# A change to a kernel

A Trainium2 kernel in raw Bass. Each change is traced through the code before it is run; then its result is given, and at the end why.

## The inputs

From the reference program:

~~~python
kernel_name = 'mk_conv_preact_d2_conv_nchw128_r2_985831'
~~~

The reference program's inputs, by name, type and shape:

~~~text
x: float32 [16, 64, 64, 64]
L0_conv_w_in: float32 [128, 64]
L0_conv_b_in: float32 [128]
L0_conv_kg_w1: float32 [128, 128]
L0_conv_kg_b1: float32 [128]
L0_conv_kg_w2: float32 [1152, 128]
L0_conv_kg_b2: float32 [1152]
L0_conv_w_out: float32 [64, 128]
L0_conv_b_out: float32 [64]
L1_conv_w_off: float32 [18, 64, 3, 3]
L1_conv_b_off: float32 [18]
L1_conv_w_mask: float32 [9, 64, 3, 3]
L1_conv_b_mask: float32 [9]
L1_conv_w_def: float32 [64, 64, 3, 3]
L1_conv_w_1x1: float32 [64, 91, 1, 1]
L1_conv_b_1x1: float32 [64]
L1_conv_bn_gamma: float32 [64]
L1_conv_bn_beta: float32 [64]
L1_conv_bn_mean: float32 [64]
L1_conv_bn_var: float32 [64]
~~~

## The kernel

This version passes the check below. Parts that the changes do not touch are left out, as marked.

~~~python
from contextlib import ExitStack
import concourse.bass as bass
from concourse import mybir
F32 = mybir.dt.float32
I32 = mybir.dt.int32
ALU = mybir.AluOpType
ACT = mybir.ActivationFunctionType
B, C, H, W = 16, 64, 64, 64
HID = 2 * C
PIX = H * W
KK = 9
CH = 512
NCH = PIX // CH
ROWS = CH // W
TILES = CH // 128
NT = PIX // 128
PW = W + 2
TR = H + 1
REC = 2 * C
OM = 41
MROW = 32
EPS = 1e-5
CONV_STEPS = KK
MISH_STEPS = 3
PLAN_FIRST = ((3, "hidden"), (4, "convolve 0"), (5, "convolve 1"), (6, "convolve 2"), (7, "mish"), (KK, "project"))
PLAN_BLOCK0 = ((1, "residual"), (2, "finish"), (3, "convolve 0"), (4, "convolve 1"), (5, "convolve 2"), (6, "mish"), (8, "project"))
PLAN_NORM = ((1, "residual"), (2, "finish"), (2, "group_mean"), (3, "group_var"), (4, "normalise 0"), (5, "normalise 1"),
             (6, "last_row"), (6, "stage 0"), (7, "to_table 0"), (8, "offsets 0"), (KK, "offsets 1"))
PLAN_PREPARE = (
    ((1, "to_pixels 0"), (1, "stage 1"), (2, "finish"), (2, "to_table 1"), (3, "offsets 2"), (4, "offsets 3"),
     (5, "to_pixels 1"), (5, "stage 2"), (6, "to_table 2"), (7, "offsets 4"), (8, "offsets 5"), (KK, "to_pixels 2"), (KK, "stage 3")),
    ((1, "to_table 3"), (2, "finish"), (2, "offsets 6"), (3, "offsets 7"), (4, "to_pixels 3"),
     (6, "points 0"), (7, "points 1"), (8, "points 2")),
    ((2, "finish"),),
)
def group(b, g, plan, sample, steps):
    done = 0
    for units, step in plan:
        if units > done:
            sample(b, g, done, units)
            done = units
        name, _, number = step.partition(" ")
        if name in steps:
            steps[name](b, g, int(number or 0))
    if done < KK:
        sample(b, g, done, KK)
GN_STEPS = 5
MATH_STEPS = 17
REC_SLOT = 32 * NCH // 2
def build(nc, ins, out):
    table = nc.dram_tensor("patch_table", (2 * TR, PW, REC), F32).ap()
# ... lines 52 to 54 left out
    with ExitStack() as ctx:
        def sb(name, shape, dt=F32):
            return ctx.enter_context(nc.sbuf_tensor(name, shape, dt))
        def ps(name):
            return ctx.enter_context(nc.psum_tensor(name, [128, CH], F32))
        def sem(name):
            return ctx.enter_context(nc.semaphore(name))
# ... lines 62 to 64 left out
        pair2 = sb("pair2", [128, 128])
        grid = sb("grid", [128, NT, 2 * KK])
        base = sb("base", [128, B])
        w_in = sb("w_in", [C, HID])
        w_out = sb("w_out", [HID, 2 * C])
        kg_w1 = sb("kg_w1", [HID, HID])
        w_om = sb("w_om", [128, 6, OM])
# ... lines 72 to 88 left out
        dev0 = sb("dev0", [128, B])
# ... lines 90 to 92 left out
        kern = sb("kern", [128, KK, B])
        xb = sb("xb", [128, 2, PIX])
        xh = sb("xh", [128, PW, PW])
        n0 = sb("n0", [C, 2, CH])
        mr0 = sb("mr0", [128, 2])
        kb = sb("kb", [128, KK])
        yc = sb("yc", [128, 2, CH])
        uc = sb("uc", [128, 2, CH])
# ... lines 101 to 133 left out
        xh_ps = ps("xh_ps")
        yo_ps = ps("yo_ps")
        tr_ps = ps("tr_ps")
        om_ps = ps("om_ps")
        ms_ps = ps("ms_ps")
# ... lines 139 to 143 left out
        set_chain = sem("set_chain")
        set_dve, set_pe, set_act = sem("set_dve"), sem("set_pe"), sem("set_act")
        tick_pe, tick_act, tick_dve, tick_pool = sem("tick_pe"), sem("tick_act"), sem("tick_dve"), sem("tick_pool")
        x_in = sem("x_in")
        scal = sem("scal")
        n0_done, xh_mm, xh_done = sem("n0_done"), sem("xh_mm"), sem("xh_done")
        conv = sem("conv")
        clip, mished, exp_done = sem("clip"), sem("mished"), sem("exp_done")
# ... lines 152 to 154 left out
        np_done = sem("np_done")
        stg_done, tr_mm, rec_done = sem("stg_done"), sem("tr_mm"), sem("rec_done")
        rec_out = [sem("rec_out0"), sem("rec_out1")]
        last_stg, last_mm, last_rec, last_out = sem("last_stg"), sem("last_mm"), sem("last_rec"), sem("last_out")
        om_mm, om_act, om_done, cat_done = sem("om_mm"), sem("om_act"), sem("om_done"), sem("cat_done")
# ... lines 160 to 167 left out
        def held(eng, who, s, v):
            eng.wait_ge(s, v)
            eng.sem_inc(tick[who], 1)
        WEIGHTS = {
# ... lines 172 to 177 left out
        ALL_WEIGHTS = 16 * len(WEIGHTS)
        b_in, kg_b1, b_out = vec[:, 0:1], vec[:, 1:2], vec[:, 2:3]
        b_om, gamma, beta = vec[0:OM, 3:4], vec[0:C, 4:5], vec[0:C, 5:6]
        bn_mean, bn_var = vec[0:C, 6:7], vec[0:C, 7:8]
        def span(c):
            return bass.ds(c * CH, CH)
        def inner(buf, lo, hi, r0, c0):
            return buf[lo:hi, bass.ds(r0, ROWS), c0:c0 + W]
        block = ctx.enter_context(nc.Block())
        @block.sync
        def _(sp):
# ... lines 189 to 192 left out
            for i in range(4):
                for h in range(2):
                    sp.dma_start(xs[64 * h:64 * h + 64, i, :], x[i, :, h * PIX // 2:(h + 1) * PIX // 2]).then_inc(xs_in[i], 16)
            for name, tile in WEIGHTS.items():
                sp.dma_start(tile, ins[name]).then_inc(weights_in, 16)
            for i in range(4, B):
                sp.wait_ge(xs_read, i - 3)
                for h in range(2):
                    sp.dma_start(xs[64 * h:64 * h + 64, i % 4, :], x[i, :, h * PIX // 2:(h + 1) * PIX // 2]).then_inc(xs_in[i % 4], 16)
            sp.wait_ge(cleared, 6)
            zero_runs = table_rows.rearrange("(a p n) d -> a p (n d)", a=3, p=110)
            zeros = xh[:, :, :].rearrange("p a b -> p (a b)")[0:110, 0:zero_runs.shape[2]]
            for a in range(3):
                sp.dma_start(zero_runs[a], zeros).then_inc(border_out, 16)
            def load_x(n):
                for h in range(2):
                    sp.dma_start(xb[64 * h:64 * h + 64, n % 2, :], x[n, :, :] if isinstance(n, int) else x[bass.ds(n, 1), :, :].rearrange("o c p -> (o c) p")).then_inc(x_in, 16)
            def store_last(n):
                sp.wait_ge(last_rec, n + 1)
                sp.dma_start(table[bass.ds((n % 2) * TR + H, 1), 1:1 + W, :].rearrange("o x d -> (o x) d"), rec_l[:, :]).then_inc(last_out, 16)
            def store_chunks(n, s):
                for j in range(2):
                    c = s * 2 + j
                    sp.wait_ge(rec_done, n * NCH + s * 2 + (j + 2))
                    for r in range(2):
                        dst = table[bass.ds((n % 2) * TR + c * ROWS, ROWS), 1:1 + W, :].rearrange("(t r) x d -> r x t d", r=2)[r]
                        sp.dma_start(dst, rec[64 * r:64 * r + 64, j, :, :]).then_inc(rec_out[j], 16)
            def store_out(b, g):
                sp.wait_ge(oc_done, b * NCH + g + 2)
                dst = y[b, :, span(g)] if isinstance(b, int) else y[bass.ds(b, 1), :, span(g)].rearrange("o c p -> (o c) p")
                sp.dma_start(dst, oc[:, :]).then_inc(oc_out, 16)
            load_x(0)
            store_last(0)
            load_x(1)
            with sp.Fori(0, NCH // 2) as s:
                store_chunks(0, s)
            def image(b, more, load):
                with sp.Fori(0, 4) as g:
                    store_out(b, g)
                if more:
                    store_last(b + 1)
                    store_chunks(b + 1, 0)
                    store_chunks(b + 1, 1)
                store_out(b, 4)
                if more:
                    store_chunks(b + 1, 2)
                store_out(b, 5)
                if more:
                    store_chunks(b + 1, 3)
                store_out(b, 6)
                store_out(b, NCH - 1)
                if load:
                    load_x(b + 2)
            with sp.Fori(0, B - 2) as b:
                image(b, True, True)
            image(B - 2, True, False)
            image(B - 1, False, False)
            sp.wait_ge(oc_out, 16 * (B * NCH + 1))
            sp.wait_ge(rec_out[0], B * REC_SLOT + 32)
            sp.wait_ge(rec_out[1], B * REC_SLOT + 32)
            sp.wait_ge(last_out, 16 * (B + 1))
            sp.wait_ge(border_out, 48)
        @block.gpsimd
        def _(pool):
            pool.memset(xh[:, :, :], 0.0).then_inc(cleared, 1)
            pool.memset(np1[:, :, :], 0.0).then_inc(cleared, 1)
            pool.memset(cat[:, :, :], 0.0).then_inc(cleared, 1)
            pool.wait_ge(border_out, 48)
            pool.wait_ge(set_dve, 1)
            def image(b):
                held(pool, "pool", rec_out[0], b * REC_SLOT + (REC_SLOT + 32))
                held(pool, "pool", rec_out[1], b * REC_SLOT + (REC_SLOT + 32))
                held(pool, "pool", last_out, b * 16 + 32)
                with pool.Fori(0, NCH) as g:
                    for k in range(KK):
                        held(pool, "pool", ixu_done, (b * NCH + g) * KK + (k + 1))
                        for t in range(TILES):
                            pool.indirect_dma_start(gat[:, k, t * 2 * REC:(t + 1) * 2 * REC], None, table_rows,
                                                    bass.IndirectOffsetOnAxis(ixu[:, k, t:t + 1], 0)).then_inc(gathered[k], 16)
            with pool.Fori(0, B) as b:
                image(b)
        @block.tensor
        def _(pe):
            def setup(out_, lhsT, rhs, last=True):
                m = pe.matmul(out_, lhsT, rhs, start=True, stop=True)
                if last:
                    m.then_inc(set_pe, 1)
# ... lines 280 to 291 left out
            pe.wait_ge(set_dve, 2)
            setup(ms_ps[:, 2 * B:3 * B], pair4[:, :], sq0[:, :])
            pe.wait_ge(set_dve, 3)
            setup(ms_ps[:, 3 * B:4 * B], w_in[:, :], dev0[0:C, :])
            pe.wait_ge(set_dve, 4)
            setup(ms_ps[:, 4 * B:5 * B], kg_w1[:, :], pooled[:, :])
            pe.wait_ge(set_act, 2)
            for k in range(KK):
                setup(ms_ps[:, (5 + k) * B:(6 + k) * B], kg_w2[:, k, :], hcx[:, :], last=(k == KK - 1))
            pe.wait_ge(set_dve, 6)
            def hidden(n):
                held(pe, "pe", x1_done, n * NCH + 1)
                with pe.Fori(0, NCH // 2) as c:
                    for j in range(2):
                        q = n * NCH + c * 2 + j
                        pe.wait_ge(n0_done, q + 2)
                        held(pe, "pe", xh_done, q + 1)
                        pe.matmul((xh_ps, yo_ps)[j][:, :], w_in[:, :], n0[:, j, :], start=True, stop=True).then_inc(xh_mm, 1)
            def project(n, s):
                for j in range(2):
                    q = n * NCH + s * 2 + j
                    pe.wait_ge(mished, (n * NCH + s * 2) * MISH_STEPS + (2 * MISH_STEPS - 1 + j))
                    pe.wait_ge(x1_done, n * NCH + s * 2 + 1)
                    pe.matmul((xh_ps, yo_ps)[j][:, :], w_out[:, :], uc[:, j, :], start=True, stop=True).then_inc(yo_mm, 1)
            def group_mean(n):
                pe.wait_ge(gn_dve, n * GN_STEPS + 1)
                pe.matmul(ms_ps[:, 0:1], pair2[:, :], aggr1[:, 0:1], start=True, stop=True).then_inc(gn_pe, 1)
            def group_var(n):
                pe.wait_ge(gn_dve, n * GN_STEPS + 4)
                pe.matmul(ms_ps[:, 1:2], pair2[:, :], sq1[:, :], start=True, stop=True).then_inc(gn_pe, 1)
            def last_row(n):
                held(pe, "pe", last_stg, n + 1)
                pe.transpose(ms_ps[0:W, 128:128 + REC], stg_l[:, :], ident[:, :]).then_inc(last_mm, 1)
                held(pe, "pe", last_rec, n + 1)
            def to_table(n, s):
                q0 = n * NCH + s * 2
                for j in range(2):
                    pe.wait_ge(stg_done, q0 + (j + 1))
                    pe.wait_ge(rec_done, q0 + 1)
                    for t in range(TILES):
                        m = pe.transpose((tr_ps, xh_ps)[j][:, t * 128:(t + 1) * 128], stg[:, j, t * 128:(t + 1) * 128], ident[:, :])
                    m.then_inc(tr_mm, 1)
            def offsets(n, c, j):
                held(pe, "pe", om_act, n * NCH + c + 1)
                for i in range(6):
                    m = pe.matmul((om_ps, yo_ps)[j][0:OM, :], w_om[:, i, :], inner(np1, 0, 128, c * ROWS + 2 * (i // 3), i % 3),
                                  start=(i == 0), stop=(i == 5))
                m.then_inc(om_mm, 1)
            def to_pixels(n, s):
                held(pe, "pe", om_done, n * NCH + s * 2 + 2)
                held(pe, "pe", px_done, n * NCH + s * 2 + 1)
                for t in range(2 * TILES):
                    m = pe.transpose(ms_ps[:, t * OM:(t + 1) * OM], omc[:, t // TILES, t % TILES * 128:(t % TILES + 1) * 128], ident[0:OM, 0:OM])
                m.then_inc(px_mm, 2)
            def sample(b, g, lo=0, hi=KK):
                q = b * NCH + g
                u0 = q * KK
                if lo == 0:
                    held(pe, "pe", zs_done, q + 1)
                    held(pe, "pe", cat_done, (b + 1) * NCH)
                    pe.matmul(z_ps[0:C, :], w_cat[:, :], cat[:, b % 2, span(g)], start=True, stop=False)
                for k in range(lo, hi + (hi == KK)):
                    if k < KK:
                        pe.wait_ge(scaled, u0 + (k + 1))
                        pe.wait_ge(tap_done, u0 + (2 if k == 0 else k + 1))
                        for t in range(TILES):
                            for d in range(2):
                                o = t * 2 * REC + d * REC
                                m = pe.matmul(tap_ps[k % 2][:, t * 128:(t + 1) * 128], gat[:, k, o:o + REC],
                                              ident[:, :], start=(d == 0), stop=(d == 1), is_transpose=True)
                        m.then_inc(tap_mm, 1)
                    if k > 0:
                        pe.wait_ge(tap_done, u0 + (k + 2))
                        pe.matmul(z_ps[0:C, :], w_tap[:, k - 1, :], val[:, (k - 1) % 3, :],
                                  start=False, stop=(k == KK)).then_inc(z_mm, 1)
            hidden(0)
            with pe.Fori(0, NCH // 2) as s:
                project(0, s)
            group_mean(0)
# ... lines 371 to 374 left out
                offsets(0, s * 2, 0)
                offsets(0, s * 2 + 1, 1)
                to_pixels(0, s)
            def image(b, more):
                steps = {"hidden": lambda b, g, i: hidden(b + 1), "project": lambda b, g, i: project(b + 1, g),
                         "group_mean": lambda b, g, i: group_mean(b + 1), "group_var": lambda b, g, i: group_var(b + 1),
                         "last_row": lambda b, g, i: last_row(b + 1), "to_table": lambda b, g, i: to_table(b + 1, i),
                         "offsets": lambda b, g, i: offsets(b + 1, i, i % 2), "to_pixels": lambda b, g, i: to_pixels(b + 1, i)} if more else {}
                group(b, 0, PLAN_FIRST, sample, steps)
                with pe.Fori(1, 4) as g:
                    group(b, g, PLAN_BLOCK0, sample, steps)
                group(b, 4, PLAN_NORM, sample, steps)
                for i in range(3):
                    group(b, 5 + i, PLAN_PREPARE[i], sample, steps)
            with pe.Fori(0, B - 1) as b:
                image(b, True)
            image(B - 1, False)
        @block.scalar
        def _(act):
            act.sem_inc(xh_done, 2)
# ... lines 395 to 401 left out
            act.wait_ge(cleared, 6)
            act.activation(rstd0[:, :], ms_ps[:, 2 * B:3 * B], ACT.Sqrt, bias=eps_c[:, :]).then_inc(set_act, 1)
            act.wait_ge(set_pe, 5)
            act.activation(hcx[:, :], ms_ps[:, 4 * B:5 * B], ACT.Relu, bias=kg_b1).then_inc(set_act, 1)
            act.activation(bn_tmp[:, :], bn_var, ACT.Sqrt, bias=eps_c[0:C, :]).then_inc(set_act, 1)
            act.wait_ge(border_out, 48)
            act.wait_ge(set_dve, 6)
            def hidden(n):
                held(act, "act", conv, n * (NCH * CONV_STEPS) + 1)
                with act.Fori(0, NCH // 2) as c:
                    for j in range(2):
                        q = n * NCH + c * 2 + j
                        held(act, "act", xh_mm, q + 3)
                        act.activation(inner(xh, 0, 128, (c * 2 + j) * ROWS + 1, 1), (xh_ps, yo_ps)[j][:, :].rearrange("p (r w) -> p r w", r=ROWS),
                                       ACT.Identity, bias=b_in).then_inc(xh_done, 1)
            def mish(n, s):
                for j in range(2):
                    q = n * NCH + s * 2 + j
                    act.wait_ge(clip, q + 1)
                    act.activation(uc[:, j, :], uc[:, j, :], ACT.Exp).then_inc(exp_done, 1)
                for j in range(2):
                    act.wait_ge(mished, (n * NCH + s * 2) * MISH_STEPS + (1 + j))
                    act.activation(rc[:, j, :], uc[:, j, :], ACT.Ln, bias=two_c[:, :]).then_inc(ln_done, 1)
                for j in range(2):
                    act.wait_ge(ln_done, n * NCH + s * 2 + (j + 1))
                    act.activation(rc[:, j, :], rc[:, j, :], ACT.Exp, scale=-1.0).then_inc(inv_done, 1)
            def group_var(n):
                act.wait_ge(gn_pe, n * 2 + 2)
                act.activation(std1[:, :], ms_ps[:, 1:2], ACT.Sqrt, bias=eps_c[:, :]).then_inc(gn_act, 1)
            def last_row(n):
                act.wait_ge(np_done, n * 2 + 2)
                act.activation(stg_l[:, :], np1[:, H, 1:1 + W], ACT.Copy).then_inc(last_stg, 1)
                act.wait_ge(last_mm, n + 1)
                act.wait_ge(last_out, n * 16 + 16)
                act.activation(rec_l[:, :], ms_ps[0:W, 128:128 + REC], ACT.Copy).then_inc(last_rec, 1)
            def stage(n, s):
                for j in range(2):
                    held(act, "act", tr_mm, n * NCH + s * 2 + (j + 1))
                    act.activation(stg[:, j, :].rearrange("p (r w) -> p r w", r=ROWS), inner(np1, 0, 128, (s * 2 + j) * ROWS, 1), ACT.Copy).then_inc(stg_done, 1)
            def to_table(n, s):
                for j in range(2):
                    act.wait_ge(tr_mm, n * NCH + s * 2 + (j + 3))
                    act.wait_ge(rec_out[j], (n * (NCH // 2) + s) * 32 + 32)
                    act.activation(rec[:, j, :, :].rearrange("p t d -> p (t d)"), (tr_ps, xh_ps)[j][:, :], ACT.Copy).then_inc(rec_done, 1)
            def offsets(n, c, j):
                q = n * NCH + c
                bank = (om_ps, yo_ps)[j]
                act.wait_ge(om_mm, q + 1)
                act.wait_ge(px_mm, q + 1)
                act.activation(omc[0:MROW, j, :], bank[0:MROW, :], ACT.Identity, bias=b_om[0:MROW, :])
                act.activation(omc[MROW:OM, j, :], bank[MROW:OM, :], ACT.Tanh, bias=half_bom[MROW:OM, :], scale=0.5).then_inc(om_act, 1)
                act.wait_ge(om_act, q + 3)
                act.activation(omc[MROW:OM, j, :], omc[MROW:OM, j, :], ACT.Identity, bias=half_c[MROW:OM, :], scale=0.5).then_inc(om_done, 1)
            def to_pixels(n, s):
                q0 = n * NCH + s * 2
                held(act, "act", om_done, q0 + 2)
                act.activation(cat[0:OM, n % 2, bass.ds(s * (2 * CH), 2 * CH)], omc[:, :, :].rearrange("p j c -> p (j c)"), ACT.Copy).then_inc(cat_done, 2)
                held(act, "act", px_mm, q0 + 4)
                act.activation(px[:, bass.ds(s * (2 * TILES), 2 * TILES), :],
                               ms_ps[:, 0:2 * TILES * OM].rearrange("p (t o) -> p t o", o=OM), ACT.Copy).then_inc(px_done, 2)
            def sample(b, g, lo=0, hi=KK, indices=1):
                q = b * NCH + g
                u0 = q * KK
                if indices and lo == 0:
                    held(act, "act", math, (b + indices) * MATH_STEPS)
                for k in range(lo, hi):
                    act.wait_ge(tap_mm, u0 + (k + 1))
                    act.wait_ge(z_mm, u0 + (k + 1))
                    act.activation(val[:, k % 3, :], tap_ps[k % 2][:, :], ACT.Copy).then_inc(tap_done, 1)
                    if indices:
                        act.activation(ixu[:, k, :], idx[:, bass.ds((q + 1) % (2 * NCH), 1), k, :].rearrange("p o t -> p (o t)"), ACT.Copy).then_inc(ixu_done, 1)
                if hi < KK:
                    return
                act.wait_ge(z_mm, u0 + (KK + 3))
                act.wait_ge(oc_done, q + 1)
                act.activation(zs[:, :], z_ps[0:C, :], ACT.Identity, bias=bn_shift[:, :], scale=bn_scale[:, :]).then_inc(zs_done, 1)
                act.wait_ge(zs_done, q + 2)
                act.activation(th[:, :], zs[:, :], ACT.Tanh, scale=0.5).then_inc(th_done, 1)
            def sample_last(b, g, lo, hi):
                sample(b, g, lo, hi, 2)
            def sample_end(b, g, lo, hi):
                sample(b, g, lo, hi, 0)
            hidden(0)
            with act.Fori(0, NCH // 2) as s:
                mish(0, s)
            group_var(0)
            last_row(0)
            with act.Fori(0, NCH // 2) as s:
# ... lines 490 to 494 left out
            act.wait_ge(math, MATH_STEPS)
            for k in range(KK):
                act.activation(ixu[:, k, :], idx[:, 0, k, :], ACT.Copy).then_inc(ixu_done, 1)
            def image(b, more):
                steps = {"hidden": lambda b, g, i: hidden(b + 1), "mish": lambda b, g, i: mish(b + 1, g),
                         "group_var": lambda b, g, i: group_var(b + 1), "last_row": lambda b, g, i: last_row(b + 1),
                         "stage": lambda b, g, i: stage(b + 1, i), "to_table": lambda b, g, i: to_table(b + 1, i),
                         "offsets": lambda b, g, i: offsets(b + 1, i, i % 2), "to_pixels": lambda b, g, i: to_pixels(b + 1, i)} if more else {}
                group(b, 0, PLAN_FIRST, sample, steps)
                with act.Fori(1, 4) as g:
                    group(b, g, PLAN_BLOCK0, sample, steps)
                group(b, 4, PLAN_NORM, sample, steps)
                for i in range(3):
                    group(b, 5 + i, PLAN_PREPARE[i], (sample, sample, sample_last if more else sample_end)[i], steps)
            with act.Fori(0, B - 1) as b:
                image(b, True)
            image(B - 1, False)
        @block.vector
        def _(dve):
            dve.sem_inc(x1_done, 1)
# ... lines 515 to 522 left out
            def then(inst):
                step[0] += 1
                inst.then_inc(chain, 1)
                dve.wait_ge(chain, step[0])
# ... lines 527 to 564 left out
            then(dve.tensor_tensor(bn_shift[:, :], bn_shift[:, :], beta, ALU.add))
            then(dve.tensor_scalar(half_bom[:, :], b_om, 0.5, None, ALU.mult))
            dve.sem_inc(set_dve, 1)
            def hidden(n):
                held(dve, "dve", n0_done, n * NCH + 1)
                held(dve, "dve", conv, n * (NCH * CONV_STEPS) + 1)
                col = bass.ds(n, 1)
                dve.tensor_copy(mr0[:, 0:1], gmean0[:, col]).then_inc(scal, 1)
                dve.tensor_copy(mr0[:, 1:2], rstd0[:, col]).then_inc(scal, 1)
                dve.tensor_copy(kb[:, :], kern[:, :, col].rearrange("p k o -> p (k o)")).then_inc(scal, 1)
                held(dve, "dve", scal, n * 3 + 3)
                held(dve, "dve", x_in, n * 32 + 32)
                with dve.Fori(0, NCH // 2) as c:
                    for j in range(2):
                        q = n * NCH + c * 2 + j
                        held(dve, "dve", xh_mm, q + 1)
                        dve.tensor_scalar(n0[:, j, :], xb[0:C, n % 2, span(c * 2 + j)], mr0[0:C, 0:1], mr0[0:C, 1:2],
                                          ALU.subtract, ALU.mult).then_inc(n0_done, 1)
            def convolve(n, s, row):
                if row == 0:
                    held(dve, "dve", xh_done, n * NCH + (NCH + 2))
                q0 = n * NCH + s * 2
                for k in range(3 * row, 3 * row + 3):
                    for j in range(2):
                        acc = yc[:, j, :].rearrange("p (r w) -> p r w", r=ROWS)
                        src = inner(xh, 0, 128, (s * 2 + j) * ROWS + k // 3, k % 3)
                        if k == 0:
                            dve.tensor_scalar(acc, src, kb[:, 0:1], None, ALU.mult).then_inc(conv, 1)
                        else:
                            dve.wait_ge(conv, q0 * CONV_STEPS + (2 * k + j))
                            dve.scalar_tensor_tensor(acc, src, kb[:, k:k + 1], acc, ALU.mult, ALU.add).then_inc(conv, 1)
                if row < 2:
                    return
                for j in range(2):
                    dve.wait_ge(yo_mm, q0 + (j + 1))
                    dve.wait_ge(conv, q0 * CONV_STEPS + (2 * KK + j))
                    dve.tensor_scalar(uc[:, j, :], yc[:, j, :], 20.0, None, ALU.min).then_inc(clip, 1)
            def mish(n, s):
                q0 = n * NCH + s * 2
                m0 = q0 * MISH_STEPS
                for j in range(2):
                    u = uc[:, j, :]
                    dve.wait_ge(exp_done, q0 + (j + 1))
                    dve.scalar_tensor_tensor(u, u, 2.0, u, ALU.add, ALU.mult).then_inc(mished, 1)
                for j in range(2):
                    dve.wait_ge(mished, m0 + (1 + j))
                    dve.tensor_tensor(yc[:, j, :], uc[:, j, :], yc[:, j, :], ALU.mult).then_inc(mished, 1)
            def project(n, s):
                q0 = n * NCH + s * 2
                m0 = q0 * MISH_STEPS
                for j in range(2):
                    dve.wait_ge(inv_done, q0 + (j + 1))
                    dve.wait_ge(mished, m0 + (3 + j))
                    dve.tensor_tensor(uc[:, j, :], yc[:, j, :], rc[:, j, :], ALU.mult).then_inc(mished, 1)
            def residual(n, s):
                for j in range(2):
                    q = n * NCH + s * 2 + j
                    own = xb[:, n % 2, span(s * 2 + j)]
                    held(dve, "dve", yo_mm, q + 3)
                    dve.scalar_tensor_tensor(own, (xh_ps, yo_ps)[j][:, :], b_out, own, ALU.add, ALU.add).then_inc(x1_done, 1)
                    held(dve, "dve", x1_done, q + 2)
                    dve.bn_stats(stat1[:, bass.ds(s * 2 + j, 1), :].rearrange("p o s -> p (o s)"), own).then_inc(st_done, 1)
            def group_mean(n):
                held(dve, "dve", st_done, n * NCH + NCH)
                dve.bn_aggr(aggr1[:, :], stat1[:, :, :].rearrange("p c s -> p (c s)")).then_inc(gn_dve, 1)
            def group_var(n):
                dve.wait_ge(gn_pe, n * 2 + 1)
                dve.tensor_copy(gmean1[:, :], ms_ps[:, 0:1]).then_inc(gn_dve, 1)
                dve.tensor_tensor(dev1[:, :], aggr1[:, 0:1], ms_ps[:, 0:1], ALU.subtract).then_inc(gn_dve, 1)
                dve.wait_ge(gn_dve, n * GN_STEPS + 3)
                dve.scalar_tensor_tensor(sq1[:, :], dev1[:, :], dev1[:, :], aggr1[:, 1:2], ALU.mult, ALU.add).then_inc(gn_dve, 1)
            def normalise(n, half):
                if half == 0:
                    dve.wait_ge(gn_act, n + 1)
                    dve.reciprocal(rstd1[:, :], std1[:, :]).then_inc(gn_dve, 1)
                    held(dve, "dve", gn_dve, n * GN_STEPS + 5)
                lo, r0 = half * C, 1 - half
                dve.tensor_scalar(np1[lo:lo + C, r0:r0 + H, 1:1 + W],
                                  xb[lo:lo + C, n % 2, :].rearrange("p (r w) -> p r w", r=H),
                                  gmean1[lo:lo + C, :], rstd1[lo:lo + C, :], ALU.subtract, ALU.mult).then_inc(np_done, 1)
            def points(n, part):
                def then(i, inst):
                    inst.then_inc(math, 1)
                    held(dve, "dve", math, n * MATH_STEPS + i)
                slots = bass.ds((n % 2) * NCH, NCH)
                if part == 0:
                    held(dve, "dve", px_done, n * NCH + (NCH + 1))
                    then(1, dve.tensor_tensor(pt[:, :, :], px[:, :, 0:2 * KK], grid[:, :, :], ALU.add))
                    then(2, dve.tensor_scalar(pt[:, :, :], pt[:, :, :], -1.0, float(H), ALU.max, ALU.min))
                    then(3, dve.tensor_copy(ti[:, :, :], pt[:, :, :]))
                    then(4, dve.tensor_copy(fl[:, :, :], ti[:, :, :]))
                    then(5, dve.tensor_tensor(w0[:, :, :], fl[:, :, :], pt[:, :, :], ALU.is_gt))
                    then(6, dve.tensor_tensor(fl[:, :, :], fl[:, :, :], w0[:, :, :], ALU.subtract))
                if part == 1:
                    then(7, dve.tensor_scalar(fl[:, :, :], fl[:, :, :], float(H - 1), None, ALU.min))
                    then(8, dve.tensor_tensor(pt[:, :, :], pt[:, :, :], fl[:, :, :], ALU.subtract))
                    then(9, dve.tensor_scalar(w0[:, :, :], pt[:, :, :], -1.0, 1.0, ALU.mult, ALU.add))
                    then(10, dve.scalar_tensor_tensor(fl[:, :, 0:KK], fl[:, :, 0:KK], float(PW), fl[:, :, KK:2 * KK], ALU.mult, ALU.add))
                    then(11, dve.tensor_scalar(idx[:, slots, :, :].rearrange("p g k t -> p g t k"),
                                               fl[:, :, 0:KK].rearrange("p (g t) k -> p g t k", g=NCH),
                                               base[:, bass.ds(n, 1)], None, ALU.add))
                if part == 2:
                    then(12, dve.tensor_tensor(w0[:, :, 0:KK], w0[:, :, 0:KK], px[:, :, MROW:OM], ALU.mult))
                    then(13, dve.tensor_tensor(pt[:, :, 0:KK], pt[:, :, 0:KK], px[:, :, MROW:OM], ALU.mult))
                    wx, wy = (w0, pt), (w0, pt)
                    for d in range(4):
                        then(14 + d, dve.tensor_tensor(
                            wgt[:, slots, :, :, d].rearrange("p g k t -> p g t k"),
                            wx[d // 2][:, :, KK:2 * KK].rearrange("p (g t) k -> p g t k", g=NCH),
                            wy[d % 2][:, :, 0:KK].rearrange("p (g t) k -> p g t k", g=NCH), ALU.mult))
            def sample(b, g, lo=0, hi=KK):
                q = b * NCH + g
                if lo == 0:
                    held(dve, "dve", math, b * MATH_STEPS + MATH_STEPS)
                for k in range(lo, hi):
                    patch = gat[:, k, :].rearrange("p (n c) -> p n c", c=C)
                    wk = wgt[:, bass.ds(q % (2 * NCH), 1), k, :, :].rearrange("p o t d -> p (o t d)")
                    dve.wait_ge(gathered[k], q * (16 * TILES) + 16 * TILES)
                    dve.tensor_tensor(patch, patch, wk.unsqueeze(2).to_broadcast([128, TILES * 4, C]), ALU.mult).then_inc(scaled, 1)
            def finish(b, g):
                q = b * NCH + g
                dve.wait_ge(th_done, q + 1)
                dve.scalar_tensor_tensor(th[:, :], th[:, :], 1.0, zs[:, :], ALU.add, ALU.mult).then_inc(mul_done, 1)
                dve.wait_ge(mul_done, q + 1)
                held(dve, "dve", oc_out, q * 16 + 16)
                dve.scalar_tensor_tensor(oc[:, :], th[:, :], 0.5, xb[0:C, b % 2, span(g)], ALU.mult, ALU.add).then_inc(oc_done, 1)
            hidden(0)
            with dve.Fori(0, NCH // 2) as s:
                for row in range(3):
                    convolve(0, s, row)
# ... lines 695 to 700 left out
                normalise(0, half)
            for part in range(3):
                points(0, part)
            def image(b, more):
                steps = {"hidden": lambda b, g, i: hidden(b + 1), "convolve": lambda b, g, i: convolve(b + 1, g, i),
                         "mish": lambda b, g, i: mish(b + 1, g), "project": lambda b, g, i: project(b + 1, g),
                         "residual": lambda b, g, i: residual(b + 1, g - 1), "group_mean": lambda b, g, i: group_mean(b + 1),
                         "group_var": lambda b, g, i: group_var(b + 1), "normalise": lambda b, g, i: normalise(b + 1, i),
                         "points": lambda b, g, i: points(b + 1, i)} if more else {}
                steps["finish"] = lambda b, g, i: finish(b, g - 1)
                group(b, 0, PLAN_FIRST, sample, steps)
                with dve.Fori(1, 4) as g:
                    group(b, g, PLAN_BLOCK0, sample, steps)
                group(b, 4, PLAN_NORM, sample, steps)
                for i in range(3):
                    group(b, 5 + i, PLAN_PREPARE[i], sample, steps)
                finish(b, NCH - 1)
            with dve.Fori(0, B - 1) as b:
                image(b, True)
            image(B - 1, False)
def kernel(**inputs):
    import numpy as np
    import concourse.bacc as bacc
    from concourse.bass_utils import run_bass_kernel_spmd
    def get(name):
        return np.asarray(inputs[name])
    arrays = {"x": np.ascontiguousarray(get("x"))}
# ... lines 728 to 736 left out
    grid[:, :, KK:] = (p[:, None, None] % W - 1) + k[None, None, :] % 3
    arrays["grid"] = grid
    arrays["base"] = np.tile((np.arange(B) % 2 * (TR * PW) + PW + 1).astype(np.float32), (128, 1))
    arrays["w_in"] = np.ascontiguousarray(get("L0_conv_w_in").T)
    arrays["w_out"] = np.tile(get("L0_conv_w_out").T, (1, 2))
    arrays["kg_w1"] = np.ascontiguousarray(get("L0_conv_kg_w1").T)
    arrays["kg_w2"] = np.ascontiguousarray(get("L0_conv_kg_w2").reshape(HID, KK, HID).transpose(2, 1, 0))
# ... lines 744 to 751 left out
    arrays["w_def"] = np.ascontiguousarray(np.tile(get("L1_conv_w_def").reshape(C, C, KK).transpose(0, 2, 1), (1, 1, 2)))
# ... lines 753 to 771 left out
    ins = {n: nc.dram_tensor("in_" + n, a.shape, mybir.dt.from_np(a.dtype), kind="ExternalInput").ap()
           for n, a in arrays.items()}
    out = nc.dram_tensor("out_0", (B, C, H, W), F32, kind="ExternalOutput").ap()
# ... lines 775 to 778 left out
~~~

## The check

Each version is built for the chip and then run in the instruction-level simulator with its race detector on. The run must end, and the outputs must be finite and agree with the reference within bounds. A version can fail by a data race, a semaphore race, a deadlock, NaN or inf, wrong values, a read of memory that it has not written, or a refusal by the build. The simulator fills memory that was never written with NaN and refuses most reads of bytes that still belong to an earlier tile.

## Change 1, to the kernel above

~~~diff
--- before.py
+++ after.py
@@ -22,16 +22,16 @@
 EPS = 1e-5
 CONV_STEPS = KK
 MISH_STEPS = 3
-PLAN_FIRST = ((3, "hidden"), (4, "convolve 0"), (5, "convolve 1"), (6, "convolve 2"), (7, "mish"), (KK, "project"))
-PLAN_BLOCK0 = ((1, "residual"), (2, "finish"), (3, "convolve 0"), (4, "convolve 1"), (5, "convolve 2"), (6, "mish"), (8, "project"))
-PLAN_NORM = ((1, "residual"), (2, "finish"), (2, "group_mean"), (3, "group_var"), (4, "normalise 0"), (5, "normalise 1"),
-             (6, "last_row"), (6, "stage 0"), (7, "to_table 0"), (8, "offsets 0"), (KK, "offsets 1"))
+PLAN_FIRST = ((1, "convolve 0"), (2, "convolve 1"), (3, "convolve 2"), (3, "exp"), (5, "mish"), (7, "project"), (KK, "residual"))
+PLAN_BLOCK0 = ((1, "finish"),) + PLAN_FIRST
+PLAN_NORM = ((1, "finish"), (1, "group_mean"), (2, "group_var"), (3, "normalise 0"), (4, "normalise 1"),
+             (5, "last_row"), (5, "stage 0"), (6, "to_table 0"), (7, "offsets 0"), (8, "offsets 1"))
 PLAN_PREPARE = (
     ((1, "to_pixels 0"), (1, "stage 1"), (2, "finish"), (2, "to_table 1"), (3, "offsets 2"), (4, "offsets 3"),
      (5, "to_pixels 1"), (5, "stage 2"), (6, "to_table 2"), (7, "offsets 4"), (8, "offsets 5"), (KK, "to_pixels 2"), (KK, "stage 3")),
     ((1, "to_table 3"), (2, "finish"), (2, "offsets 6"), (3, "offsets 7"), (4, "to_pixels 3"),
      (6, "points 0"), (7, "points 1"), (8, "points 2")),
-    ((2, "finish"),),
+    ((1, "finish"), (3, "hidden 0"), (4, "hidden 1"), (5, "hidden 2"), (6, "hidden 3")),
 )
 def group(b, g, plan, sample, steps):
     done = 0
@@ -65,7 +65,7 @@
         pair2 = sb("pair2", [128, 128])
         grid = sb("grid", [128, NT, 2 * KK])
         base = sb("base", [128, B])
-        w_in = sb("w_in", [C, HID])
+        w_in = sb("w_in", [128, HID])
         w_out = sb("w_out", [HID, 2 * C])
         kg_w1 = sb("kg_w1", [HID, HID])
         w_om = sb("w_om", [128, 6, OM])
@@ -93,7 +93,7 @@
         kern = sb("kern", [128, KK, B])
         xb = sb("xb", [128, 2, PIX])
         xh = sb("xh", [128, PW, PW])
-        n0 = sb("n0", [C, 2, CH])
+        n0 = sb("n0", [128, 2, CH])
         mr0 = sb("mr0", [128, 2])
         kb = sb("kb", [128, KK])
         yc = sb("yc", [128, 2, CH])
@@ -144,7 +144,7 @@
         set_chain = sem("set_chain")
         set_dve, set_pe, set_act = sem("set_dve"), sem("set_pe"), sem("set_act")
         tick_pe, tick_act, tick_dve, tick_pool = sem("tick_pe"), sem("tick_act"), sem("tick_dve"), sem("tick_pool")
-        x_in = sem("x_in")
+        x_in = [sem("x_in_lower"), sem("x_in_upper")]
         scal = sem("scal")
         n0_done, xh_mm, xh_done = sem("n0_done"), sem("xh_mm"), sem("xh_done")
         conv = sem("conv")
@@ -204,9 +204,10 @@
             zeros = xh[:, :, :].rearrange("p a b -> p (a b)")[0:110, 0:zero_runs.shape[2]]
             for a in range(3):
                 sp.dma_start(zero_runs[a], zeros).then_inc(border_out, 16)
-            def load_x(n):
-                for h in range(2):
-                    sp.dma_start(xb[64 * h:64 * h + 64, n % 2, :], x[n, :, :] if isinstance(n, int) else x[bass.ds(n, 1), :, :].rearrange("o c p -> (o c) p")).then_inc(x_in, 16)
+            def load_x(n, h):
+                if not isinstance(n, int) or n > 0:
+                    sp.wait_ge(x_in[h], n * 16)
+                sp.dma_start(xb[C * h:C * h + C, n % 2, :], x[n, :, :] if isinstance(n, int) else x[bass.ds(n, 1), :, :].rearrange("o c p -> (o c) p")).then_inc(x_in[h], 16)
             def store_last(n):
                 sp.wait_ge(last_rec, n + 1)
                 sp.dma_start(table[bass.ds((n % 2) * TR + H, 1), 1:1 + W, :].rearrange("o x d -> (o x) d"), rec_l[:, :]).then_inc(last_out, 16)
@@ -221,12 +222,16 @@
                 sp.wait_ge(oc_done, b * NCH + g + 2)
                 dst = y[b, :, span(g)] if isinstance(b, int) else y[bass.ds(b, 1), :, span(g)].rearrange("o c p -> (o c) p")
                 sp.dma_start(dst, oc[:, :]).then_inc(oc_out, 16)
-            load_x(0)
+            for n in range(2):
+                load_x(n, 1)
+                load_x(n, 0)
             store_last(0)
-            load_x(1)
             with sp.Fori(0, NCH // 2) as s:
                 store_chunks(0, s)
             def image(b, more, load):
+                if load:
+                    sp.wait_ge(np_done, b * 2 + 2)
+                    load_x(b + 2, 1)
                 with sp.Fori(0, 4) as g:
                     store_out(b, g)
                 if more:
@@ -242,7 +247,7 @@
                 store_out(b, 6)
                 store_out(b, NCH - 1)
                 if load:
-                    load_x(b + 2)
+                    load_x(b + 2, 0)
             with sp.Fori(0, B - 2) as b:
                 image(b, True, True)
             image(B - 2, True, False)
@@ -292,21 +297,22 @@
             pe.wait_ge(set_dve, 2)
             setup(ms_ps[:, 2 * B:3 * B], pair4[:, :], sq0[:, :])
             pe.wait_ge(set_dve, 3)
-            setup(ms_ps[:, 3 * B:4 * B], w_in[:, :], dev0[0:C, :])
+            setup(ms_ps[:, 3 * B:4 * B], w_in[0:C, :], dev0[0:C, :])
             pe.wait_ge(set_dve, 4)
             setup(ms_ps[:, 4 * B:5 * B], kg_w1[:, :], pooled[:, :])
             pe.wait_ge(set_act, 2)
             for k in range(KK):
                 setup(ms_ps[:, (5 + k) * B:(6 + k) * B], kg_w2[:, k, :], hcx[:, :], last=(k == KK - 1))
             pe.wait_ge(set_dve, 6)
-            def hidden(n):
+            def hidden(n, s):
                 held(pe, "pe", x1_done, n * NCH + 1)
-                with pe.Fori(0, NCH // 2) as c:
-                    for j in range(2):
-                        q = n * NCH + c * 2 + j
-                        pe.wait_ge(n0_done, q + 2)
-                        held(pe, "pe", xh_done, q + 1)
-                        pe.matmul((xh_ps, yo_ps)[j][:, :], w_in[:, :], n0[:, j, :], start=True, stop=True).then_inc(xh_mm, 1)
+                held(pe, "pe", rec_done, n * NCH + 1)
+                held(pe, "pe", om_act, n * NCH + 2)
+                for j in range(2):
+                    q = n * NCH + s * 2 + j
+                    pe.wait_ge(n0_done, q + 2)
+                    held(pe, "pe", xh_done, q + 1)
+                    pe.matmul((xh_ps, yo_ps)[j][:, :], w_in[C:, :], n0[C:, j, :], start=True, stop=True).then_inc(xh_mm, 1)
             def project(n, s):
                 for j in range(2):
                     q = n * NCH + s * 2 + j
@@ -364,7 +370,8 @@
                         pe.wait_ge(tap_done, u0 + (k + 2))
                         pe.matmul(z_ps[0:C, :], w_tap[:, k - 1, :], val[:, (k - 1) % 3, :],
                                   start=False, stop=(k == KK)).then_inc(z_mm, 1)
-            hidden(0)
+            for s in range(NCH // 2):
+                hidden(0, s)
             with pe.Fori(0, NCH // 2) as s:
                 project(0, s)
             group_mean(0)
@@ -375,20 +382,25 @@
                 offsets(0, s * 2, 0)
                 offsets(0, s * 2 + 1, 1)
                 to_pixels(0, s)
-            def image(b, more):
-                steps = {"hidden": lambda b, g, i: hidden(b + 1), "project": lambda b, g, i: project(b + 1, g),
+            def image(b, more, further):
+                steps = {"project": lambda b, g, i: project(b + 1, g),
                          "group_mean": lambda b, g, i: group_mean(b + 1), "group_var": lambda b, g, i: group_var(b + 1),
                          "last_row": lambda b, g, i: last_row(b + 1), "to_table": lambda b, g, i: to_table(b + 1, i),
                          "offsets": lambda b, g, i: offsets(b + 1, i, i % 2), "to_pixels": lambda b, g, i: to_pixels(b + 1, i)} if more else {}
+                if further:
+                    steps["hidden"] = lambda b, g, i: hidden(b + 2, i)
                 group(b, 0, PLAN_FIRST, sample, steps)
                 with pe.Fori(1, 4) as g:
                     group(b, g, PLAN_BLOCK0, sample, steps)
                 group(b, 4, PLAN_NORM, sample, steps)
                 for i in range(3):
                     group(b, 5 + i, PLAN_PREPARE[i], sample, steps)
-            with pe.Fori(0, B - 1) as b:
-                image(b, True)
-            image(B - 1, False)
+            for s in range(NCH // 2):
+                hidden(1, s)
+            with pe.Fori(0, B - 2) as b:
+                image(b, True, True)
+            image(B - 2, True, False)
+            image(B - 1, False, False)
         @block.scalar
         def _(act):
             act.sem_inc(xh_done, 2)
@@ -406,19 +418,17 @@
             act.activation(bn_tmp[:, :], bn_var, ACT.Sqrt, bias=eps_c[0:C, :]).then_inc(set_act, 1)
             act.wait_ge(border_out, 48)
             act.wait_ge(set_dve, 6)
-            def hidden(n):
+            def hidden(n, s):
                 held(act, "act", conv, n * (NCH * CONV_STEPS) + 1)
-                with act.Fori(0, NCH // 2) as c:
-                    for j in range(2):
-                        q = n * NCH + c * 2 + j
-                        held(act, "act", xh_mm, q + 3)
-                        act.activation(inner(xh, 0, 128, (c * 2 + j) * ROWS + 1, 1), (xh_ps, yo_ps)[j][:, :].rearrange("p (r w) -> p r w", r=ROWS),
-                                       ACT.Identity, bias=b_in).then_inc(xh_done, 1)
+                for j in range(2):
+                    held(act, "act", xh_mm, n * NCH + s * 2 + (j + 3))
+                    act.activation(inner(xh, 0, 128, (s * 2 + j) * ROWS + 1, 1), (xh_ps, yo_ps)[j][:, :].rearrange("p (r w) -> p r w", r=ROWS),
+                                   ACT.Identity, bias=b_in).then_inc(xh_done, 1)
+            def exp(n, s):
+                for j in range(2):
+                    act.wait_ge(clip, n * NCH + s * 2 + (j + 1))
+                    act.activation(uc[:, j, :], uc[:, j, :], ACT.Exp).then_inc(exp_done, 1)
             def mish(n, s):
-                for j in range(2):
-                    q = n * NCH + s * 2 + j
-                    act.wait_ge(clip, q + 1)
-                    act.activation(uc[:, j, :], uc[:, j, :], ACT.Exp).then_inc(exp_done, 1)
                 for j in range(2):
                     act.wait_ge(mished, (n * NCH + s * 2) * MISH_STEPS + (1 + j))
                     act.activation(rc[:, j, :], uc[:, j, :], ACT.Ln, bias=two_c[:, :]).then_inc(ln_done, 1)
@@ -481,8 +491,10 @@
                 sample(b, g, lo, hi, 2)
             def sample_end(b, g, lo, hi):
                 sample(b, g, lo, hi, 0)
-            hidden(0)
+            for s in range(NCH // 2):
+                hidden(0, s)
             with act.Fori(0, NCH // 2) as s:
+                exp(0, s)
                 mish(0, s)
             group_var(0)
             last_row(0)
@@ -495,20 +507,25 @@
             act.wait_ge(math, MATH_STEPS)
             for k in range(KK):
                 act.activation(ixu[:, k, :], idx[:, 0, k, :], ACT.Copy).then_inc(ixu_done, 1)
-            def image(b, more):
-                steps = {"hidden": lambda b, g, i: hidden(b + 1), "mish": lambda b, g, i: mish(b + 1, g),
+            def image(b, more, further):
+                steps = {"exp": lambda b, g, i: exp(b + 1, g), "mish": lambda b, g, i: mish(b + 1, g),
                          "group_var": lambda b, g, i: group_var(b + 1), "last_row": lambda b, g, i: last_row(b + 1),
                          "stage": lambda b, g, i: stage(b + 1, i), "to_table": lambda b, g, i: to_table(b + 1, i),
                          "offsets": lambda b, g, i: offsets(b + 1, i, i % 2), "to_pixels": lambda b, g, i: to_pixels(b + 1, i)} if more else {}
+                if further:
+                    steps["hidden"] = lambda b, g, i: hidden(b + 2, i)
                 group(b, 0, PLAN_FIRST, sample, steps)
                 with act.Fori(1, 4) as g:
                     group(b, g, PLAN_BLOCK0, sample, steps)
                 group(b, 4, PLAN_NORM, sample, steps)
                 for i in range(3):
                     group(b, 5 + i, PLAN_PREPARE[i], (sample, sample, sample_last if more else sample_end)[i], steps)
-            with act.Fori(0, B - 1) as b:
-                image(b, True)
-            image(B - 1, False)
+            for s in range(NCH // 2):
+                hidden(1, s)
+            with act.Fori(0, B - 2) as b:
+                image(b, True, True)
+            image(B - 2, True, False)
+            image(B - 1, False, False)
         @block.vector
         def _(dve):
             dve.sem_inc(x1_done, 1)
@@ -565,7 +582,15 @@
             then(dve.tensor_tensor(bn_shift[:, :], bn_shift[:, :], beta, ALU.add))
             then(dve.tensor_scalar(half_bom[:, :], b_om, 0.5, None, ALU.mult))
             dve.sem_inc(set_dve, 1)
-            def hidden(n):
+            def hidden(n, s):
+                if isinstance(s, int) and s == 0:
+                    image_scalars(n)
+                for j in range(2):
+                    q = n * NCH + s * 2 + j
+                    held(dve, "dve", xh_mm, q + 1)
+                    dve.tensor_scalar(n0[C:, j, :], xb[C:, n % 2, span(s * 2 + j)], mr0[C:, 0:1], mr0[C:, 1:2],
+                                      ALU.subtract, ALU.mult).then_inc(n0_done, 1)
+            def image_scalars(n):
                 held(dve, "dve", n0_done, n * NCH + 1)
                 held(dve, "dve", conv, n * (NCH * CONV_STEPS) + 1)
                 col = bass.ds(n, 1)
@@ -573,13 +598,7 @@
                 dve.tensor_copy(mr0[:, 1:2], rstd0[:, col]).then_inc(scal, 1)
                 dve.tensor_copy(kb[:, :], kern[:, :, col].rearrange("p k o -> p (k o)")).then_inc(scal, 1)
                 held(dve, "dve", scal, n * 3 + 3)
-                held(dve, "dve", x_in, n * 32 + 32)
-                with dve.Fori(0, NCH // 2) as c:
-                    for j in range(2):
-                        q = n * NCH + c * 2 + j
-                        held(dve, "dve", xh_mm, q + 1)
-                        dve.tensor_scalar(n0[:, j, :], xb[0:C, n % 2, span(c * 2 + j)], mr0[0:C, 0:1], mr0[0:C, 1:2],
-                                          ALU.subtract, ALU.mult).then_inc(n0_done, 1)
+                held(dve, "dve", x_in[1], n * 16 + 16)
             def convolve(n, s, row):
                 if row == 0:
                     held(dve, "dve", xh_done, n * NCH + (NCH + 2))
@@ -617,6 +636,7 @@
                     dve.wait_ge(mished, m0 + (3 + j))
                     dve.tensor_tensor(uc[:, j, :], yc[:, j, :], rc[:, j, :], ALU.mult).then_inc(mished, 1)
             def residual(n, s):
+                held(dve, "dve", x_in[0], n * 16 + 16)
                 for j in range(2):
                     q = n * NCH + s * 2 + j
                     own = xb[:, n % 2, span(s * 2 + j)]
@@ -688,7 +708,8 @@
                 dve.wait_ge(mul_done, q + 1)
                 held(dve, "dve", oc_out, q * 16 + 16)
                 dve.scalar_tensor_tensor(oc[:, :], th[:, :], 0.5, xb[0:C, b % 2, span(g)], ALU.mult, ALU.add).then_inc(oc_done, 1)
-            hidden(0)
+            for s in range(NCH // 2):
+                hidden(0, s)
             with dve.Fori(0, NCH // 2) as s:
                 for row in range(3):
                     convolve(0, s, row)
@@ -701,12 +722,14 @@
                 normalise(0, half)
             for part in range(3):
                 points(0, part)
-            def image(b, more):
-                steps = {"hidden": lambda b, g, i: hidden(b + 1), "convolve": lambda b, g, i: convolve(b + 1, g, i),
+            def image(b, more, further):
+                steps = {"convolve": lambda b, g, i: convolve(b + 1, g, i),
                          "mish": lambda b, g, i: mish(b + 1, g), "project": lambda b, g, i: project(b + 1, g),
-                         "residual": lambda b, g, i: residual(b + 1, g - 1), "group_mean": lambda b, g, i: group_mean(b + 1),
+                         "residual": lambda b, g, i: residual(b + 1, g), "group_mean": lambda b, g, i: group_mean(b + 1),
                          "group_var": lambda b, g, i: group_var(b + 1), "normalise": lambda b, g, i: normalise(b + 1, i),
                          "points": lambda b, g, i: points(b + 1, i)} if more else {}
+                if further:
+                    steps["hidden"] = lambda b, g, i: hidden(b + 2, i)
                 steps["finish"] = lambda b, g, i: finish(b, g - 1)
                 group(b, 0, PLAN_FIRST, sample, steps)
                 with dve.Fori(1, 4) as g:
@@ -715,9 +738,12 @@
                 for i in range(3):
                     group(b, 5 + i, PLAN_PREPARE[i], sample, steps)
                 finish(b, NCH - 1)
-            with dve.Fori(0, B - 1) as b:
-                image(b, True)
-            image(B - 1, False)
+            for s in range(NCH // 2):
+                hidden(1, s)
+            with dve.Fori(0, B - 2) as b:
+                image(b, True, True)
+            image(B - 2, True, False)
+            image(B - 1, False, False)
 def kernel(**inputs):
     import numpy as np
     import concourse.bacc as bacc
@@ -737,7 +763,7 @@
     grid[:, :, KK:] = (p[:, None, None] % W - 1) + k[None, None, :] % 3
     arrays["grid"] = grid
     arrays["base"] = np.tile((np.arange(B) % 2 * (TR * PW) + PW + 1).astype(np.float32), (128, 1))
-    arrays["w_in"] = np.ascontiguousarray(get("L0_conv_w_in").T)
+    arrays["w_in"] = np.ascontiguousarray(np.tile(get("L0_conv_w_in").T, (2, 1)))
     arrays["w_out"] = np.tile(get("L0_conv_w_out").T, (1, 2))
     arrays["kg_w1"] = np.ascontiguousarray(get("L0_conv_kg_w1").T)
     arrays["kg_w2"] = np.ascontiguousarray(get("L0_conv_kg_w2").reshape(HID, KK, HID).transpose(2, 1, 0))
~~~

### Trace

1. Hunks in order.
 - Plans: convolve, exp, mish, project and residual now share one group; the norm steps move one unit earlier; `hidden 0..3` go into group 7.
 - `w_in` and `n0` become 128 partitions.
 - `x_in` becomes two semaphores.
 - SP: `load_x(n, h)` with a wait; both images loaded first; the upper half is reloaded at the image start after `np_done`, the lower half at its end.
 - PE: setup uses `w_in[0:C]`; `hidden(n, s)` reads `w_in[C:]` and `n0[C:]`, and waits on `rec_done` and `om_act`; banks `xh_ps`, `yo_ps`.
 - ACT: `hidden(n, s)`, `exp` split from `mish`.
 - DVE: `image_scalars`, upper-half `n0`, and `residual(b+1, g)` waiting on `x_in[0]`.
 - All three: `further`, `hidden(1)` in the prologue, loop B-2.
 - Host: `w_in` tiled twice.

2. Shapes. `np.tile(get("L0_conv_w_in").T, (2, 1))` is 128 x HID, matching the tile. `w_in` and `n0` already reserved their bytes on every partition, so growth is zero. The matmul has K = 64 with both operands starting at partition 64, a legal row start by the Trainium skill's TensorE page, and output at 0. The DVE op has input, scalars and output all at partition 64, one quadrant. The setup matmul pairs `w_in[0:C]` with `dev0[0:C]`, 64 and 64.

3. Are there correct values on partitions 64..127? `xb[C:]` gets the same `x[n]` as the lower half. `mr0` is copied over all 128 rows. `xs` puts the same channel at p and p+64, and `rstd0[:, :]` comes from a matmul with `pair4[:, :]` over 128 output rows. The contents of `pair4` and the writer of `gmean0` are in left-out lines. The printed `rstd0` covers 128 rows, and nothing printed makes the upper rows differ.

4. Upper reload: does it overwrite live data? For b=0 it fills slot 0 with image 2 after `np_done >= 2`. Users of `xb[C:, 0]` are hidden(0), residual(0), bn_stats, and `normalise(0, 1)`, which makes the second increment. `finish` reads `xb[0:C]` only. Middle trip b=7: `np_done >= 16`, image 7 normalised during image 6. Last, b=13: 28, loading image 15. The wait on both normalise increments closes it.

5. Lower reload for b+2 follows `store_out(b, NCH - 1)`, which waits `oc_done >= 8b+9`; seeded 1, that is finish(b,7), the last reader. The new hidden no longer touches the lower half, so nothing reads it before `residual(b+2, ·)`, which holds on `x_in[0] >= (b+2)*16+16`.

6. Load semaphores. Prologue: load_x(0,1), load_x(0,0), then load_x(1,1) waits 16 on its own semaphore, likewise load_x(1,0). For n=2 the wait is 32. So one DMA per semaphore is in flight, and a wait for 16(n+1) cannot be met by partial increments of two DMAs, the hazard named on the Trainium skill's DMA page. DVE waits 16 for n=0 and 256 for n=15, matching 16 loads per half.

7. `load_x(1)` formerly came after `store_last(0)`. Could the early slot-1 write hit aliased `xs`? The declaration of `xs` is left out. Image 0's load was already unguarded at the same place, and `xb` is its own `sb` allocation. The pool waits `set_dve` before its first gather writes, which fits `xs` sharing `gat` instead. No printed line places `xs` on `xb`; a small residue stays.

8. PSUM reuse by the new `hidden(n)` in image n-2. The last writer of `xh_ps` is to_table(n-1,3), read by ACT with a `rec_done` increment. Its seed is 1, because `store_chunks` waits 2 for chunk 0. `rec_done >= 8n+1` means all n images. Numbers: n=1 gives 9, n=2 17, n=15 121. `yo_ps` was last used by offsets(n-1,7), read before `om_act`; seed 2 (ACT waits q+3 after its own increment), so `8n+2` is all of them. Residual's reads close by `x1_done >= 8n+1`. For n=0 the values 1, 2 and 1 are the seeds.

9. Next writer after hidden is project(n,0). It needs `mished`, which needs convolve(n), whose row 0 holds on `xh_done >= 8n+10`, all eight ACT reads with seed 2. Both banks are free then, even though hidden now comes a whole image group earlier.

10. `xh`, `kb`, `mr0`. hidden(b+2) rewrites `xh` on ACT after `conv >= (b+2)*72+1`; images up to b+1 are convolved in groups 0..3. DVE waits the same value before `kb`, and `n0_done >= 8n+1` before `mr0`. n=1 waits 73, exactly convolve(0) with its seed. `scal` goes 3, 6, ..., 48.

11. `n0` ring. DVE waits `xh_mm >= q+1`, seed 2, so matmul q-2 is done; PE waits `n0_done >= q+2`; ACT waits `xh_mm >= q+3`. For q=16, 17, 18 the waits on `xh_mm` are 17, 18, 19 against a count starting at 18. The chain crosses `s` boundaries unchanged, and all three engines place each `hidden s` at the same unit, so no cycle arises.

12. Group order for g=0. Unit 1..3 convolve; DVE's clip needs `yo_mm` of the prior pair. ACT exp at 3 needs `clip`. DVE mish at 5 needs `exp_done`, and ACT Ln at 5 needs `mished`. DVE project at 7 needs `inv_done`; PE project at 7 needs `mished` and `x1_done >= q0+1`, the prior group's residual. Residual at 9 needs `yo_mm >= q+3` from PE unit 7. DVE has issued scales 7 and 8 first, so PE is not blocked. ACT's tail needs `oc_done` from finish(g-1), which for g=1..4 is at DVE unit 1; for g=0 it is the seed or the previous image's last finish. Every dependence points backward in the plan.

13. Group 4: finish at 1, then group_mean needs `st_done >= 8n+8`, met because residual(b+1,3) now ends group 3. group_var 2, normalise 3 and 4, last_row 5 after `np_done`; to_table 6; offsets 7 and 8. The loop then ends with `sample(b, g, 8, KK)`. SP: store_out(b,3), store_last, chunks 0 and 1 come before store_out(b,4). finish(b,5) at group 6 unit 2 needs that store, while chunk 1 was recorded at group 5 unit 2. finish(b,6), now unit 1 of group 7, needs store_out(b,5), behind chunk 2 from group 5 unit 6. No cycle.

14. Could the SP wait deadlock image_scalars? hidden(b+2) in group 7 needs the upper load issued at image b's start. SP arrives there after store_out(b-1,7), and normalise(b) ran in image b-1. For b=0 normalise ran in the prologue. It is satisfied before the need.

15. Prologue and ends. DVE runs points(0) then hidden(1); ACT waits `math >= 17`, writes `ixu`, then hidden(1); PE reaches it after to_pixels(0). No engine waits on a later step. The loop covers hidden 2..15; images 14 and 15 pass `further=False`, and `steps` lacks the key, so `group` skips it. Image 14 keeps `sample_last`. `s` is a Python integer at every call, so `image_scalars` runs once per image.

16. Weighing. No certain fault was found. The riskiest new access is the early DMA into `xb[C:, b % 2]`, closed by `sp.wait_ge(np_done, b * 2 + 2)`; next is hidden's write into `xh_ps` and `yo_ps`, closed by the `rec_done` and `om_act` waits. The remaining doubt is the unseen `pair4` and `gmean0` lines and where `xs` lies. The forecast is that the version should pass.

Verdict before the run: it passes the check (chance of passing: 86 in 100).

### Result

The version passed the check.

## Why change 1 passed

A near version failed with a semaphore race:

~~~text
SemaphoreRace: DVE (I-6140) waits for semaphore $117 x_in_upper >= 16, which can be met by SP (I-121) (incremented it to 16) and also by SP (I-123) (incremented it to 32): on hardware the wait may pass after either.
~~~

From that version to this one:

~~~diff
--- before.py
+++ after.py
@@ -206,4 +206,6 @@
                 sp.dma_start(zero_runs[a], zeros).then_inc(border_out, 16)
             def load_x(n, h):
+                if not isinstance(n, int) or n > 0:
+                    sp.wait_ge(x_in[h], n * 16)
                 sp.dma_start(xb[C * h:C * h + C, n % 2, :], x[n, :, :] if isinstance(n, int) else x[bass.ds(n, 1), :, :].rearrange("o c p -> (o c) p")).then_inc(x_in[h], 16)
             def store_last(n):
~~~

The upper-half loads share one semaphore, `x_in[1]`, and this is where the change could most easily break. The prologue issues `load_x(0, 1)` and `load_x(1, 1)` with only the lower-half load of image 0 between them, while the Vector engine waits `held(dve, "dve", x_in[1], n * 16 + 16)`, which is 16 for image 0.

The near version lacks `sp.wait_ge(x_in[h], n * 16)`. Its message says that the wait for `x_in_upper >= 16` can be met by I-121 or by I-123. These are likely the upper loads of images 0 and 1. The Trainium skill's DMA page gives the chip's side: up to 16 engines each post their own +1, so two DMAs in flight on one semaphore can together reach 16 before the first has landed.

In this version image 1's load waits for 16 and image 2's for 32, so each semaphore has one DMA in flight. The `np_done` wait does not replace this: for b = 0 it shows that image 0 was normalised, but not that image 1's load has landed.

Live data is kept by other lines. `sp.wait_ge(np_done, b * 2 + 2)` precedes the upper reload, and `rec_done`, `om_act` and `x1_done` guard the two PSUM banks that the earlier `hidden` writes. The pass settles nothing about the chip.

The trace in hindsight. The forecast was right. Step 6 decided it: it has load_x(1,1) wait for 16 on its own semaphore and load 2 wait for 32, and names the partial increments of two DMAs as the hazard. The near run shows that hazard for the upper semaphore. Step 16 ranked the `np_done` and PSUM guards as the riskiest instead, and no run shown removes those.

Recounted: 16 and 256 for the upper wait, 8b+9, 8n+10, 73, and 17, 18, 19 against 18 all hold.



Steps 3 and 7 rested on left-out lines. The pass settles, for the simulator, the doubt about `pair4` and `gmean0` on the upper partitions and the doubt about `xs` lying on `xb`.

To carry over. When loads are issued further ahead on a semaphore that counts up per image, and the consumer waits for one image's count rather than for the total of all the loads in flight, check that the next image's DMAs are issued only after the previous image's full count on that semaphore, or after the consumer's wait for that count. A guard on the buffer's last reader need not supply either order.
